# Order of the bias add, column adds and store for the last row block in the kernel's closing loop

A Trainium2 kernel in Tile, reviewed for correctness before it was run.

## The reference

~~~python
import numpy as np
import jax
import jax.numpy as jnp
def _softmax(x, axis=-1):
    return jax.nn.softmax(x, axis=axis)
def _gelu(x):
    return jax.nn.gelu(x, approximate=True)
def _silu(x):
    return jax.nn.silu(x)
def _sigmoid(x):
    return jax.nn.sigmoid(x)
def _layernorm(x, axis=-1, eps=1e-05):
    m = jnp.mean(x, axis=axis, keepdims=True)
    v = jnp.var(x, axis=axis, keepdims=True)
    return (x - m) / jnp.sqrt(v + eps)
def _scatter_add(tgt, idx, src, axis=0):
    return tgt.at[idx].add(src)
def _segment_sum(src, seg, n):
    return jax.ops.segment_sum(src, seg, n)
kernel_name = 'mk_adaln_ffn_d1_seqx_r2_a36507'
def setup_inputs(seed: int=0):
    np.random.seed(seed)
    _w = jnp.asarray
    def _rec_inputs():
        import jax
        import jax.numpy as jnp
        _rk = jax.random.key(seed)
        x = -0.000125 + 0.9999 * jax.random.normal(jax.random.fold_in(_rk, 1), (4, 1024, 1024), jnp.float32)
        _lenS = 1024 - jax.random.randint(jax.random.fold_in(_rk, 7), (4,), 0, max(1, 1024 // 4) + 1, jnp.int32)
        _lenS2 = 1024 - jax.random.randint(jax.random.fold_in(_rk, 8), (4,), 0, max(1, 1024 // 4) + 1, jnp.int32)
        fside_BxSxS_0 = -1.52775e-05 + 0.999936 * jax.random.normal(jax.random.fold_in(_rk, 11), (4, 1024, 1024), jnp.float32)
        cond_512 = -5.03954e-05 + 1.00559 * jax.random.normal(jax.random.fold_in(_rk, 12), (4, 256), jnp.float32)
        return (x, fside_BxSxS_0, cond_512)
    x, fside_BxSxS_0, cond_512 = _rec_inputs()
    def _L0_cond_setup():
        import jax, jax.numpy as jnp
        from jax import lax
        import numpy as np
        B, T, C, TD = (8, 1024, 1024, 256)
        def _bi_wkv(r, k, v, w, u, time_emb):
            tf = jax.nn.sigmoid(jnp.sum(time_emb, axis=-1))[:, None, None]
            decay = jnp.exp(-jnp.exp(w.astype(jnp.float32)))[None, :] * (0.5 + 0.5 * tf[:, :, 0])
            kf = k.astype(jnp.float32)
            vf = v.astype(jnp.float32)
            ek = jnp.exp(jnp.minimum(kf, 30.0))
            ekv = ek * vf
            def step(carry, x):
                a, b = carry
                ekv_t, ek_t = x
                a = a * decay + ekv_t
                b = b * decay + ek_t
                return ((a, b), (a, b))
            ekv_t = jnp.swapaxes(ekv, 0, 1)
            ek_t = jnp.swapaxes(ek, 0, 1)
            init = (jnp.zeros_like(decay), jnp.zeros_like(decay))
            _, (nf, df) = lax.scan(step, init, (ekv_t, ek_t))
            _, (nb, db) = lax.scan(step, init, (ekv_t, ek_t), reverse=True)
            nf = jnp.swapaxes(nf, 0, 1)
            df = jnp.swapaxes(df, 0, 1)
            nb = jnp.swapaxes(nb, 0, 1)
            db = jnp.swapaxes(db, 0, 1)
            euk = jnp.exp(jnp.minimum(u.astype(jnp.float32)[None, None, :] + kf, 30.0))
            num = nf + nb - ekv + euk * vf
            den = df + db - ek + euk
            base = jax.nn.sigmoid(r.astype(jnp.float32)) * (num / jnp.maximum(den, 1e-08))
            out = base * (0.8 + 0.2 * tf)
            return out.astype(r.dtype)
        key = jax.random.key(seed)
        ks = jax.random.split(key, 6)
        return {'r': jax.random.normal(ks[0], (B, T, C), dtype=jnp.float32), 'k': jax.random.normal(ks[1], (B, T, C), dtype=jnp.float32), 'v': jax.random.normal(ks[2], (B, T, C), dtype=jnp.float32), 'w': jax.random.normal(ks[3], (C,), dtype=jnp.float32), 'u': jax.random.normal(ks[4], (C,), dtype=jnp.float32), 'time_emb': jax.random.normal(ks[5], (B, TD), dtype=jnp.float32)}
    _L0_cond_all = _L0_cond_setup()
    _L0_cond_in = {k: v for k, v in _L0_cond_all.items() if k in ('w', 'u')}
    del _L0_cond_all
    def _L0_ffn_setup():
        import jax, jax.numpy as jnp
        import numpy as np
        def binarize_weight(w):
            alpha = jnp.mean(jnp.abs(w), axis=tuple(range(1, w.ndim)), keepdims=True)
            bw = jnp.where(w >= 0, 1.0, -1.0) * alpha
            return jax.lax.stop_gradient(bw - w) + w
        key = jax.random.key(seed)
        k1, k2, k3 = jax.random.split(key, 3)
        in_features, out_features = (1024, 1024)
        x = jax.random.normal(k1, (8, 1024, in_features), dtype=jnp.float32)
        std = np.sqrt(2.0 / out_features).astype(np.float32)
        weight = jax.random.normal(k2, (out_features, in_features), dtype=jnp.float32) * std
        bias = jax.random.normal(k3, (out_features,), dtype=jnp.float32) * 0.01
        return {'x': x, 'weight': weight, 'bias': bias}
    _L0_ffn_all = _L0_ffn_setup()
    _L0_ffn_in = {k: v for k, v in _L0_ffn_all.items() if k in ('weight', 'bias')}
    del _L0_ffn_all
    return {'x': x, 'fside_BxSxS_0': fside_BxSxS_0, 'cond_512': cond_512, 'L0_cond_w': _L0_cond_in['w'], 'L0_cond_u': _L0_cond_in['u'], 'L0_ffn_weight': _L0_ffn_in['weight'], 'L0_ffn_bias': _L0_ffn_in['bias']}
def reference(x, fside_BxSxS_0, cond_512, L0_cond_w, L0_cond_u, L0_ffn_weight, L0_ffn_bias):
    import jax
    import jax.numpy as jnp
    def _L0_cond_ref(r, k, v, w, u, time_emb):
        import jax, jax.numpy as jnp
        from jax import lax
        import numpy as np
        B, T, C, TD = (8, 1024, 1024, 256)
        def _bi_wkv(r, k, v, w, u, time_emb):
            tf = jax.nn.sigmoid(jnp.sum(time_emb, axis=-1))[:, None, None]
            decay = jnp.exp(-jnp.exp(w.astype(jnp.float32)))[None, :] * (0.5 + 0.5 * tf[:, :, 0])
            kf = k.astype(jnp.float32)
            vf = v.astype(jnp.float32)
            ek = jnp.exp(jnp.minimum(kf, 30.0))
            ekv = ek * vf
            def step(carry, x):
                a, b = carry
                ekv_t, ek_t = x
                a = a * decay + ekv_t
                b = b * decay + ek_t
                return ((a, b), (a, b))
            ekv_t = jnp.swapaxes(ekv, 0, 1)
            ek_t = jnp.swapaxes(ek, 0, 1)
            init = (jnp.zeros_like(decay), jnp.zeros_like(decay))
            _, (nf, df) = lax.scan(step, init, (ekv_t, ek_t))
            _, (nb, db) = lax.scan(step, init, (ekv_t, ek_t), reverse=True)
            nf = jnp.swapaxes(nf, 0, 1)
            df = jnp.swapaxes(df, 0, 1)
            nb = jnp.swapaxes(nb, 0, 1)
            db = jnp.swapaxes(db, 0, 1)
            euk = jnp.exp(jnp.minimum(u.astype(jnp.float32)[None, None, :] + kf, 30.0))
            num = nf + nb - ekv + euk * vf
            den = df + db - ek + euk
            base = jax.nn.sigmoid(r.astype(jnp.float32)) * (num / jnp.maximum(den, 1e-08))
            out = base * (0.8 + 0.2 * tf)
            return out.astype(r.dtype)
        return _bi_wkv(r, k, v, w, u, time_emb)
    def _L0_ffn_ref(x, weight, bias):
        import jax, jax.numpy as jnp
        import numpy as np
        def binarize_weight(w):
            alpha = jnp.mean(jnp.abs(w), axis=tuple(range(1, w.ndim)), keepdims=True)
            bw = jnp.where(w >= 0, 1.0, -1.0) * alpha
            return jax.lax.stop_gradient(bw - w) + w
        bw = binarize_weight(weight)
        return jnp.einsum('bsi,oi->bso', x, bw) + bias
    x = x + _L0_ffn_ref(_L0_cond_ref(x, fside_BxSxS_0, fside_BxSxS_0, L0_cond_w, L0_cond_u, cond_512), L0_ffn_weight, L0_ffn_bias)
    return x
_drawn_inputs = setup_inputs
def setup_inputs(seed=0):
    import zlib
    import numpy as np
    out = dict(_drawn_inputs(seed))
    spreads = {}
    factors = {'L0_ffn_bias': 6.25}
    for name, (base, spread) in spreads.items():
        noise = np.random.default_rng([zlib.crc32(name.encode()), seed]).standard_normal(out[name].shape)
        drawn = base * np.exp(spread * noise) if base else spread * noise
        out[name] = jnp.asarray(drawn.astype(out[name].dtype))
    for name, factor in factors.items():
        out[name] = (out[name] * factor).astype(out[name].dtype)
    return out
~~~

## The kernel before

This version passed the check below.

~~~python
from contextlib import ExitStack
import math
import concourse.bass as bass
import concourse.tile as tile
from concourse import mybir
from concourse.masks import make_identity
from concourse._compat import with_exitstack
F32 = mybir.dt.float32
F32R = mybir.dt.float32r
AF = mybir.ActivationFunctionType
ALU = mybir.AluOpType
AX = mybir.AxisListType
E30 = math.exp(30.0)
G_MIN = 2.0**-40
F32_MAX = 3.4028234663852886e38
@with_exitstack
def kernel_body(
    ctx: ExitStack,
    tc: tile.TileContext,
    x: bass.AP,
    kv: bass.AP,
    time_emb: bass.AP,
    w: bass.AP,
    u: bass.AP,
    weight: bass.AP,
    bias: bass.AP,
    out: bass.AP,
):
    nc = tc.nc
    P = 128
    B, T, C = x.shape
    TD = time_emb.shape[1]
    NT = T // P
    NC = C // P
    H = 512
    NH = T // H
    PER = H // P
    const = ctx.enter_context(tc.tile_pool(name="const", bufs=1))
    gpool = ctx.enter_context(tc.tile_pool(name="gpool", bufs=3 * NC - 1))
    rows = ctx.enter_context(tc.tile_pool(name="rows", bufs=2))
    gate_rows = ctx.enter_context(tc.tile_pool(name="gate_rows", bufs=4))
    resid = ctx.enter_context(tc.tile_pool(name="resid", bufs=2))
    work = ctx.enter_context(tc.tile_pool(name="work", bufs=2))
    eu_pool = ctx.enter_context(tc.tile_pool(name="eu_pool", bufs=3))
    own = ctx.enter_context(tc.tile_pool(name="own", bufs=2))
    den_pool = ctx.enter_context(tc.tile_pool(name="den_pool", bufs=3))
    num_pool = ctx.enter_context(tc.tile_pool(name="num_pool", bufs=3))
    ps_c = ctx.enter_context(tc.tile_pool(name="ps_c", bufs=1, space=bass.MemoryType.PSUM))
    ps_k = ctx.enter_context(tc.tile_pool(name="ps_k", bufs=1, space=bass.MemoryType.PSUM))
    ps_g = ctx.enter_context(tc.tile_pool(name="ps_g", bufs=1, space=bass.MemoryType.PSUM))
    ps_o = ctx.enter_context(tc.tile_pool(name="ps_o", bufs=3, space=bass.MemoryType.PSUM))
    k_rows = {}
    sg_rows = {}
    x_res = {}
    x_pairs = {}
    k_ps = {}
    sg_ps = {}
    dens = {}
    nums = {}
    eus = {}
    euks = {}
    gated = {}
    inits = {}
    prods = {}
    z_sb = {}
    turned = {}
    w_rows = {}
    def log_exp_tables():
        nc.scalar.preload_act_table_set("natural_log_exp_and_others")
    def column_block(t, g):
        b, cc = divmod(g, NC)
        return t[b, :, cc * P : (cc + 1) * P].rearrange("(n p) c -> p n c", p=P)
    def load_k(g):
        t = rows.tile([P, NT, P], F32, tag="k_rows", name=f"k_rows_{g}")
        nc.sync.dma_start(out=t, in_=column_block(kv, g))
        k_rows[g] = t
    def load_gate(g):
        t = gate_rows.tile([P, NT, P], F32, tag="sg_rows", name=f"sg_rows_{g}")
        nc.sync.dma_start(out=t, in_=column_block(x, g))
        sg_rows[g] = t
    def act_gate(g):
        nc.scalar.activation(sg_rows[g], sg_rows[g], AF.Sigmoid)
    def group(q):
        b, r = divmod(q, NH * NC)
        h, oc = divmod(r, NC)
        return b, h, oc
    def pair_of(t, q):
        b, h, oc = group(q)
        return t[b, h * H : (h + 1) * H, oc * P : (oc + 2) * P].rearrange(
            "(n p) c -> p n c", p=P
        )
    def hold(q, t):
        x_pairs[q] = t
        x_res[q], x_res[q + 1] = t[:, :, :P], t[:, :, P:]
    def stage(q):
        t = resid.tile([P, PER, 2 * P], F32, tag="x_res", name=f"staged_{q}")
        hold(q, t)
    def store(q):
        nc.sync.dma_start(out=pair_of(out, q), in_=x_pairs[q])
    def add_x(b, n):
        rows = slice(2 * n * P, 2 * (n + 1) * P)
        nc.gpsimd.dma_start(
            out=out[b, rows, :], in_=x[b, rows, :], accum_op=ALU.add, max_dma_last_dim=8192
        )
    def column(tag, *shape):
        return const.tile([P, *shape], F32, tag=tag, name=tag)
    ident = column("ident", P)
    make_identity(nc, ident)
    setup = own.tile([P, T], F32, tag="euk", name="setup")
    ub_rows = setup[: 2 * NC, :P]
    w_channels = setup[:NC, H : H + P]
    ones = setup[:B, P : 2 * P]
    emb = setup[:B, 2 * P : 2 * P + TD]
    tf_col = const.tile([B, 1], F32, tag="tf_col", name="tf_col")
    tf_diag = const.tile([B, B], F32, tag="tf_diag", name="tf_diag")
    wub = column("wub", 3, NC)
    bias_col = wub[:, 2, :]
    half = column("half", B)
    neg_s = column("neg_s", B)
    ew = column("ew", NC)
    dec0 = column("dec0", NC)
    decay = column("decay", B, NC)
    gain = column("gain", B, NC)
    inv_g = column("inv_g", B, NC)
    ln_g = column("ln_g", B, NC)
    u_g = column("u_g", B, NC)
    top = column("top", B, NC)
    floor = column("floor", B, NC)
    bank = ps_c.tile([P, H], F32, tag="bank", name="bank")
    decay_ps = bank[:, : B * NC].rearrange("p (b n) -> p b n", n=NC)
    edge = column("edge", B, NC)
    def scalars_of_batches():
        nc.vector.memset(ones, 1.0)
        nc.vector.tensor_reduce(tf_col, emb, AX.X, ALU.add)
        nc.scalar.activation(tf_col, tf_col, AF.Exp, scale=-1.0)
        nc.vector.tensor_scalar(tf_col, tf_col, 1.0, F32_MAX, ALU.add, ALU.min)
        nc.vector.reciprocal(tf_col, tf_col)
        nc.vector.tensor_scalar(tf_diag, ident[:B, :B], tf_col, None, ALU.mult)
    def spread_tf():
        tf = ps_o.tile([P, B], F32, tag="po", name="tf")
        nc.tensor.matmul(tf, ones, tf_diag, start=True, stop=True)
        return tf
    def decay_of_channels(wub_ps):
        nc.tensor.transpose(wub_ps[:, :NC], w_channels, ident[:NC, :NC])
        nc.vector.tensor_copy(wub[:, 0, :], wub_ps[:, :NC])
        nc.scalar.activation(ew, wub[:, 0, :], AF.Exp)
        nc.scalar.activation(dec0, ew, AF.Exp, scale=-1.0)
    def others_of_channels(wub_ps):
        ub = wub_ps[:, NC : 3 * NC]
        nc.tensor.transpose(ub, ub_rows, ident[: 2 * NC, : 2 * NC])
        nc.scalar.copy(wub[:, 1:, :], ub.rearrange("p (i n) -> p i n", n=NC))
    def over_batches(t):
        return t.unsqueeze(1).to_broadcast([P, B, NC])
    def scalars_of_both(tf):
        nc.vector.tensor_scalar(half, tf, 0.5, 0.5, ALU.mult, ALU.add)
        nc.vector.tensor_mul(
            decay, over_batches(dec0), half.unsqueeze(2).to_broadcast([P, B, NC])
        )
        nc.vector.tensor_copy(decay_ps, decay)
        nc.gpsimd.tensor_scalar(gain, decay, -1.0, 1.0, ALU.mult, ALU.add)
        nc.gpsimd.tensor_scalar(edge, decay, 1.0, None, ALU.add)
        nc.gpsimd.tensor_mul(gain, gain, edge)
        nc.gpsimd.tensor_scalar(gain, gain, G_MIN, None, ALU.max)
    def scalars_of_own_terms():
        nc.scalar.activation(ln_g, gain, AF.Ln)
        nc.gpsimd.tensor_sub(u_g, over_batches(wub[:, 1, :]), ln_g)
        nc.vector.reciprocal(inv_g, gain)
        nc.gpsimd.tensor_scalar(top, inv_g, E30, None, ALU.mult)
        nc.gpsimd.tensor_mul(edge, decay, inv_g)
        nc.gpsimd.tensor_scalar(floor, inv_g, 1e-8, None, ALU.mult)
    def scalars_needed_late(tf):
        nc.vector.tensor_scalar(neg_s, tf, -0.2, -0.8, ALU.mult, ALU.add)
        nc.gpsimd.tensor_scalar(neg_s, neg_s, 1.0 / C, None, ALU.mult)
    wT = const.tile([P, NC, C], F32R, tag="wT", name="wT")
    alpha = const.tile([P, NC], F32, tag="alpha", name="alpha")
    out_scale = column("out_scale", B, NC)
    shift = const.tile([P, 1], F32, tag="shift", name="shift")
    def load_weight(oc):
        wr = resid.tile([P, C], F32, tag="x_res", name=f"w_rows_{oc}")
        nc.sync.dma_start(out=wr, in_=weight[oc * P : (oc + 1) * P, :])
        w_rows[oc] = wr
    def prepare_weight(oc):
        wr = w_rows[oc]
        for h in range(NC // PER):
            tr = ps_o.tile([P, PER, P], F32, tag="po", name=f"wtr_{oc}_{h}")
            for j in range(PER):
                ic = h * PER + j
                nc.tensor.transpose(tr[:, j, :], wr[:, ic * P : (ic + 1) * P], ident)
            nc.scalar.activation(
                wT[:, h * PER : (h + 1) * PER, oc * P : (oc + 1) * P],
                tr,
                AF.Sign,
                scale=2.0**100,
                bias=shift,
            )
        nc.scalar.activation(wr, wr, AF.Abs, accum_out=alpha[:, oc : oc + 1])
    def out_scales():
        for b in range(B):
            nc.scalar.activation(
                out_scale[:, b, :], alpha, AF.Copy, scale=neg_s[:, b : b + 1]
            )
    def pe_transpose_k(g):
        kT = ps_k.tile([P, T], F32, tag="kT", name=f"kT_{g}")
        for s in range(NT):
            nc.tensor.transpose(kT[:, s * P : (s + 1) * P], k_rows[g][:, s, :], ident)
        k_ps[g] = kT
    def pe_transpose_gate(g):
        t = ps_g.tile([P, T], F32, tag="sgT", name=f"sgT_{g}")
        for s in range(NT):
            nc.tensor.transpose(t[:, s * P : (s + 1) * P], sg_rows[g][:, s, :], ident)
        sg_ps[g] = t
    def act_exponentials(g):
        b, cc = divmod(g, NC)
        den = den_pool.tile([P, T], F32, tag="den", name=f"den_{g}")
        nc.scalar.activation(den, k_ps[g], AF.Exp)
        dens[g] = den
    def act_own_exponentials(g):
        b, cc = divmod(g, NC)
        eu = eu_pool.tile([P, T], F32, tag="eu", name=f"eu_{g}")
        nc.scalar.activation(eu, k_ps[g], AF.Exp, bias=u_g[:, b, cc : cc + 1])
        eus[g] = eu
    halves = [slice(h * H, (h + 1) * H) for h in range(NH)]
    first_parts = [slice(0, H // 2), slice(H // 2, H), slice(H, T)]
    first_rows = []
    first_ps = []
    def load_first_k():
        for i, ts in enumerate(first_parts):
            t = rows.tile([P, NT, P], F32, tag="k_rows", name="k_rows_0") if i == 0 else (
                eu_pool.tile([P, NT, P], F32, tag="eu", name=f"k_rows_0_{i}")
            )
            blocks = slice(ts.start // P, ts.stop // P)
            nc.sync.dma_start(out=t[:, blocks, :], in_=column_block(kv, 0)[:, blocks, :])
            first_rows.append(t)
            if i == 0:
                nc.sync.dma_start(out=emb, in_=time_emb)
    def pe_transpose_first_k(i):
        ts = first_parts[i]
        pool, tag = (ps_k, "kT") if i == 2 else (ps_o, "po")
        t = pool.tile([P, ts.stop - ts.start], F32, tag=tag, name=f"kT_0_{i}")
        for j in range(ts.start // P, ts.stop // P):
            at = j * P - ts.start
            nc.tensor.transpose(t[:, at : at + P], first_rows[i][:, j, :], ident)
        first_ps.append(t)
    def act_first_exponentials(i):
        if i == 0:
            dens[0] = den_pool.tile([P, T], F32, tag="den", name="den_0")
        nc.scalar.activation(dens[0][:, first_parts[i]], first_ps[i], AF.Exp)
    def first_numerator(i):
        ts = first_parts[i]
        if i == 0:
            nums[0] = num_pool.tile([P, T], F32, tag="num", name="num_0")
        num = nums[0]
        nc.vector.scalar_tensor_tensor(
            num[:, ts], dens[0][:, ts], E30, first_ps[i], ALU.min, ALU.mult
        )
        nc.vector.tensor_tensor_scan(
            num[:, ts],
            decay_ps[:, 0, :1].to_broadcast([P, ts.stop - ts.start]),
            num[:, ts],
            num[:, ts.start - 1 : ts.start] if i else 0.0,
            ALU.mult,
            ALU.add,
        )
    def first_own_terms():
        eu = eu_pool.tile([P, T], F32, tag="eu", name="eu_0")
        euk = own.tile([P, T], F32, tag="euk", name="euk_0")
        eus[0], euks[0] = eu, euk
        for i, ts in enumerate(first_parts):
            nc.scalar.activation(eu[:, ts], first_ps[i], AF.Exp, bias=u_g[:, 0, :1])
            nc.vector.scalar_tensor_tensor(
                euk[:, ts], eu[:, ts], top[:, 0, :1], first_ps[i], ALU.min, ALU.mult
            )
    def pool_clamp(g):
        nc.gpsimd.tensor_scalar(dens[g], dens[g], E30, 0.0, ALU.min, ALU.max)
    def dve_numerator_terms(g):
        num = num_pool.tile([P, T], F32, tag="num", name=f"num_{g}")
        nc.vector.scalar_tensor_tensor(num, dens[g], E30, k_ps[g], ALU.min, ALU.mult)
        nums[g] = num
    def dve_own_terms(g):
        b, cc = divmod(g, NC)
        euk = own.tile([P, T], F32, tag="euk", name=f"euk_{g}")
        nc.vector.scalar_tensor_tensor(
            euk, eus[g], top[:, b, cc : cc + 1], k_ps[g], ALU.min, ALU.mult
        )
        euks[g] = euk
    def decay_row(g):
        b, cc = divmod(g, NC)
        return decay_ps[:, b, cc : cc + 1].to_broadcast([P, T])
    def forward(g, t):
        nc.vector.tensor_tensor_scan(t, decay_row(g), t, 0.0, ALU.mult, ALU.add)
    def act_edge(g, t, which):
        b, cc = divmod(g, NC)
        init = work.tile([P, 1], F32, tag=which, name=f"{which}_{g}")
        nc.scalar.activation(
            init, t[:, T - 1 :], AF.Copy, scale=edge[:, b, cc : cc + 1]
        )
        inits[g, which] = init
    def backward(g, t, which):
        back = t[:, ::-1]
        nc.vector.tensor_tensor_scan(
            back, decay_row(g), back, inits[g, which], ALU.mult, ALU.add
        )
    def dma_own_numerator(g):
        nc.gpsimd.dma_start(out=nums[g], in_=euks[g], accum_op=ALU.add)
    def dve_denominator(g, ts=slice(0, T)):
        b, cc = divmod(g, NC)
        nc.vector.scalar_tensor_tensor(
            dens[g][:, ts], eus[g][:, ts], top[:, b, cc : cc + 1], dens[g][:, ts],
            ALU.min, ALU.add,
        )
    def floor_den(g, ts=slice(0, T), engine=nc.gpsimd):
        b, cc = divmod(g, NC)
        engine.tensor_scalar(
            dens[g][:, ts], dens[g][:, ts], F32_MAX, floor[:, b, cc : cc + 1],
            ALU.min, ALU.max,
        )
    def act_log(g, ts=slice(0, T)):
        b, cc = divmod(g, NC)
        nc.scalar.activation(
            eus[g][:, ts], dens[g][:, ts], AF.Ln, scale=gain[:, b, cc : cc + 1]
        )
    def act_reciprocal(g, ts=slice(0, T)):
        b, cc = divmod(g, NC)
        rec = eus[g][:, ts]
        nc.scalar.activation(
            rec, rec, AF.Exp, scale=-1.0, bias=ln_g[:, b, cc : cc + 1]
        )
    def den_product(g, ts=slice(0, T), engine=nc.gpsimd):
        engine.tensor_mul(dens[g][:, ts], dens[g][:, ts], eus[g][:, ts])
    def num_product(g, ts=slice(0, T), engine=nc.gpsimd):
        engine.tensor_mul(nums[g][:, ts], nums[g][:, ts], eus[g][:, ts])
    def dve_newton_gate(g, ts=slice(0, T)):
        den = dens[g][:, ts]
        nc.vector.scalar_tensor_tensor(
            den, den, -2.0, sg_ps[g][:, ts], ALU.add, ALU.mult
        )
    def gated_product(g, ts=slice(0, T), engine=nc.gpsimd):
        engine.tensor_mul(nums[g][:, ts], dens[g][:, ts], nums[g][:, ts])
    def act_hi(g, h):
        t = gpool.tile([P, 2, H], F32R, tag="gated", name=f"gated_{g}_{h}")
        nc.scalar.copy(t[:, 0, :], nums[g][:, h * H : (h + 1) * H])
        gated[divmod(g, NC) + (h,)] = t
    def lo_part(g, h, engine=nc.gpsimd):
        t = gated[divmod(g, NC) + (h,)]
        engine.tensor_sub(
            t[:, 1, :], nums[g][:, h * H : (h + 1) * H], t[:, 0, :].bitcast(F32)
        )
    def pe_product(q, blocks):
        b, h, oc = group(q)
        if q not in prods:
            prods[q] = ps_o.tile([P, H], F32, tag="po", name=f"po_{q}")
        for cc in blocks:
            for i in range(2):
                nc.tensor.matmul(
                    prods[q],
                    wT[:, cc, oc * P : (oc + 1) * P],
                    gated[b, cc, h][:, i, :],
                    start=(cc == 0 and i == 0),
                    stop=(cc == NC - 1 and i == 1),
                )
    def act_scale(q):
        b, h, oc = group(q)
        one = slice(oc, oc + 1)
        z = work.tile([P, H], F32, tag="z", name=f"z_{q}")
        nc.scalar.activation(
            z, prods[q], AF.Identity, scale=out_scale[:, b, one], bias=bias_col[:, one]
        )
        z_sb[q] = z
    def pe_turn(q):
        t = ps_o.tile([P, PER, P], F32, tag="po", name=f"turned_{q}")
        for s in range(PER):
            nc.tensor.transpose(t[:, s, :], z_sb[q][:, s * P : (s + 1) * P], ident)
        turned[q] = t
    wide = {}
    x_rows = {}
    last = B - 1
    def load_x_rows(n, pool, tag):
        t = pool.tile([P, C], F32, tag=tag, name=f"x_rows_{n}")
        nc.sync.dma_start(out=t, in_=x[last, n * P : (n + 1) * P, :])
        x_rows[n] = t
    alpha_of_rows = const.tile([NC, P], F32, tag="alpha_of_rows", name="alpha_of_rows")
    alpha_dram = nc.dram_tensor("alpha_of_last", (C,), F32, kind="Internal").ap()
    def store_alpha():
        t = ps_o.tile([NC, P], F32, tag="po", name="alpha_turned")
        nc.tensor.transpose(t, out_scale[:, last, :], ident)
        nc.scalar.copy(alpha_of_rows, t)
        nc.sync.dma_start(
            out=alpha_dram.rearrange("(n p) -> n p", p=P), in_=alpha_of_rows
        )
    def load_along_rows(pool, tag, name, values):
        t = pool.tile([P, C], F32, tag=tag, name=name)
        nc.sync.dma_start(out=t, in_=values.unsqueeze(0).to_broadcast([P, C]))
        return t
    def open_wide(n, part):
        if n == 2:
            wide[2, 0] = ps_o.tile([P, H], F32, tag="po", name="wide_t")
            wide[2, 1] = bank
        elif n in (0, 3, 5):
            pool, tag = (ps_g, "sgT") if n == 3 else (ps_k, "kT")
            t = pool.tile([P, 2, H], F32, tag=tag, name=f"wide_{n}")
            wide[n, 0], wide[n, 1] = t[:, 0, :], t[:, 1, :]
        else:
            t = ps_o.tile([P, H], F32, tag="po", name=f"wide_{n}_{part}")
            wide[n, part] = t
    def pe_wide_columns(t, n, cols, blocks, ends=(0, NC - 1)):
        h, s = divmod(n, PER)
        for cc in blocks:
            for i in range(2):
                nc.tensor.matmul(
                    t,
                    gated[last, cc, h][:, i, s * P : (s + 1) * P],
                    wT[:, cc, cols],
                    start=(cc == ends[0] and i == 0),
                    stop=(cc == ends[1] and i == 1),
                )
    def pe_wide_product(n, part, blocks):
        if (n, part) not in wide:
            open_wide(n, part)
        pe_wide_columns(wide[n, part], n, columns(part), blocks)
    def columns(part):
        return slice(part * H, (part + 1) * H)
    def leave_columns(ps, n, cols):
        nc.vector.tensor_mul(ps, ps, alpha_rows[:, cols])
        xs = x_rows[n][:, cols]
        nc.vector.tensor_add(xs, xs, ps)
    def leave_wide(n, part):
        leave_columns(wide[n, part], n, columns(part))
    begun = NT - 2
    partial_ps = {}
    partials = []
    def pe_partial(part):
        t = ps_o.tile([P, H], F32, tag="po", name=f"partial_{part}")
        pe_wide_columns(t, begun, columns(part), range(NC - 3), (0, NC - 4))
        partial_ps[part] = t
    def act_partial(part):
        if part == 0:
            partials.append(resid.tile([P, C], F32, tag="x_res", name="partial"))
        nc.scalar.copy(partials[0][:, columns(part)], partial_ps[part])
    def act_leave(q):
        if q % 2 == 0:
            stage(q)
        nc.scalar.copy(x_res[q], turned[q])
        if q % 2 == 1:
            store(q - 1)
    steps = B * NC
    lag = NC + 1
    front, back = range(NC // 2), range(NC // 2, NC)
    parts = {g: [[] for _ in range(5)] for g in range(steps)}
    late = {g: [] for g in range(steps)}
    groups = NH * NC
    def pieces(qs):
        return [(q, part) for q in qs for part in (front, back)]
    def fill(g, part, items):
        for i, piece in enumerate(items):
            ahead, at = divmod(part + i, 5)
            parts[g + ahead][at].append(piece)
    for g in range(lag, 2 * NC + 1):
        q = 2 * (g - lag)
        for part, piece in (
            (0, (q, range(0, 4))), (1, (q, range(4, 7))), (2, (q, range(7, 8))),
            (2, (q + 1, range(0, 2))), (3, (q + 1, range(2, 5))), (4, (q + 1, range(5, 8))),
        ):
            parts[g][part].append(piece)
    q, g = groups, 2 * NC
    fill(g, 4, pieces(range(q, 2 * q)))
    parts[g + 1][0] = [(q, range(NC // 2, NC - 1))]
    parts[g + 1][1].insert(0, (q, range(NC - 1, NC)))
    q, g = 2 * groups, 3 * NC
    for i in range(3):
        parts[g][1 + i].append((q + i, front))
        (parts[g][2 + i] if i < 2 else parts[g + 1][0]).append((q + i, range(NC // 2, NC - 1)))
        late[g + 1].append((q + i, range(NC - 1, NC)))
    for part, piece in enumerate(pieces((q + 3, q + 4))):
        parts[g + 1][1 + part].append(piece)
    fill(g + 2, 0, pieces(range(q + 5, q + groups)))
    adds = {g: [] for g in range(steps + 1)}
    for b in range(B - 1):
        for n in range(NT // 2):
            adds[min((b + 2) * NC + 2 * n, steps)].append((b, n))
    gates = {g: (g + 1, g + 2) if g % 2 == 1 and g < steps - 1 else () for g in range(steps)}
    gates[0] = (0, 1)
    gate_loads = {g: [g + 2 if g <= NC else g + 3] for g in range(steps - 3)}
    gate_loads[NC].append(NC + 3)
    gate_loads[steps - 3] = []
    g = 3 * NC
    gates[g], gates[g + 1] = gates[g + 1], ()
    gate_loads[g] = []
    with tc.manual_schedule():
        nc.scalar.dma_start(out=w_channels, in_=w.rearrange("(n c) -> n c", c=P))
        log_exp_tables()
        load_first_k()
        for i, v in enumerate((u, bias)):
            nc.gpsimd.dma_start(
                out=ub_rows[i * NC : (i + 1) * NC, :],
                in_=v.rearrange("(n c) -> n c", c=P),
            )
        load_k(1)
        load_gate(0)
        load_gate(1)
        nc.vector.memset(shift, 2.0**-60)
        wub_ps = ps_g.tile([P, T], F32, tag="sgT", name="wub_ps")
        scalars_of_batches()
        decay_of_channels(wub_ps)
        pe_transpose_first_k(0)
        tf = spread_tf()
        act_first_exponentials(0)
        scalars_of_both(tf)
        pe_transpose_first_k(1)
        act_first_exponentials(1)
        pe_transpose_first_k(2)
        act_first_exponentials(2)
        others_of_channels(wub_ps)
        first_numerator(0)
        first_numerator(1)
        scalars_of_own_terms()
        first_numerator(2)
        first_own_terms()
        scalars_needed_late(tf)
        fresh, ready, scaled, leaving = [], [], [], []
        def product(pieces):
            for q, blocks in pieces:
                pe_product(q, blocks)
                if blocks[-1] == NC - 1:
                    fresh.append(q)
        def done():
            while fresh:
                ready.append(fresh.pop(0))
        def scale():
            while ready:
                scaled.append(ready.pop(0))
                act_scale(scaled[-1])
        def turn():
            if scaled:
                leaving.append(scaled.pop(0))
                pe_turn(leaving[-1])
        def leave():
            if leaving:
                act_leave(leaving.pop(0))
        for g in range(steps):
            b, cc = divmod(g, NC)
            final = g == steps - 1
            if g + 2 < steps:
                load_k(g + 2)
                for i in gate_loads[g]:
                    load_gate(i)
            else:
                load_x_rows(g + 2 - steps, rows, "k_rows")
                load_x_rows(g + 4 - steps, gate_rows, "sg_rows")
            if g < NC:
                load_weight(g)
            if final:
                alpha_rows = load_along_rows(den_pool, "den", "alpha_rows", alpha_dram)
            if g > 0:
                dve_denominator(g - 1)
                dma_own_numerator(g - 1)
            for i in adds[g]:
                add_x(*i)
            if final:
                done()
            scale()
            if final:
                act_partial(1)
            done()
            if g > 1:
                act_hi(g - 2, 0)
                act_hi(g - 2, 1)
            product(parts[g][0])
            if final:
                pe_wide_product(1, 1, range(NC - 3))
                pe_wide_product(2, 0, range(NC - 3))
            turn()
            if g > 0:
                floor_den(g - 1)
            if g > 0 and not adds[g]:
                act_log(g - 1)
            pool_clamp(g)
            if g > 1:
                lo_part(g - 2, 0)
                lo_part(g - 2, 1)
            product(late[g][:2])
            if late[g]:
                done()
            if g > 0:
                forward(g, nums[g])
            act_edge(g, nums[g], "edge_num")
            if g > 0 and adds[g]:
                act_log(g - 1)
            if g > 0:
                act_reciprocal(g - 1)
                den_product(g - 1)
            if g > 0:
                dve_own_terms(g)
            scale()
            done()
            leave()
            if 1 <= g <= NC:
                prepare_weight(g - 1)
            if g == NC:
                out_scales()
            if not final:
                pe_transpose_k(g + 1)
                product(late[g][2:])
                act_exponentials(g + 1)
                act_own_exponentials(g + 1)
            scale()
            product(parts[g][1])
            turn()
            if final:
                for i in ((1, 0), (1, 1), (2, 0)):
                    pe_wide_product(*i, range(NC - 3, NC - 2))
                pe_wide_product(0, 0, range(NC - 2))
            backward(g, nums[g], "edge_num")
            if final:
                dma_own_numerator(g)
            if g > 0:
                num_product(g - 1)
            forward(g, dens[g])
            act_edge(g, dens[g], "edge_den")
            leave()
            done()
            scale()
            product(parts[g][2])
            if g == steps - 2:
                pe_partial(0)
            if g > 0:
                dve_newton_gate(g - 1)
            if g > 0 and not final:
                gated_product(g - 1)
            for i in gates[g]:
                act_gate(i)
            if gates[g]:
                log_exp_tables()
            pe_transpose_gate(g)
            if g == 3 * NC - 1:
                load_gate(g + 4)
            product(parts[g][3])
            turn()
            if g == steps - 2:
                leave()
                act_partial(0)
                pe_partial(1)
            if parts[g][4]:
                done()
            product(parts[g][4])
            if g == steps - 2:
                pe_wide_product(1, 0, range(NC - 3))
            leave()
            backward(g, dens[g], "edge_den")
            if not final:
                dve_numerator_terms(g + 1)
            if g == NC:
                store_alpha()
        g = steps - 1
        for n in (begun, 4):
            load_x_rows(n, gate_rows, "sg_rows")
        for ts in halves:
            dve_denominator(g, ts)
        for ts in halves:
            floor_den(g, ts, nc.vector)
            act_log(g, ts)
        for ts in halves:
            act_reciprocal(g, ts)
        gate = num_pool.tile([P, T], F32, tag="num", name="gate_of_last")
        nc.scalar.copy(gate, sg_ps[g])
        sg_ps[g] = gate
        for i in ((0, 1), (2, 1), (3, 0), (3, 1)):
            pe_wide_product(*i, range(NC - 2))
        gated_product(g - 1, engine=nc.vector)
        for h in range(NH):
            act_hi(g - 1, h)
        for h, ts in enumerate(halves):
            den_product(g, ts, nc.vector)
            num_product(g, ts, nc.vector)
            dve_newton_gate(g, ts)
            gated_product(g, ts, nc.vector)
            act_hi(g, h)
            lo_part(g - 1, h, nc.vector)
            lo_part(g, h, nc.vector)
        for n in (5, 7):
            load_x_rows(n, eu_pool, "eu")
        bias_rows = load_along_rows(eu_pool, "eu", "bias_rows", bias)
        def add_bias(n, engine=nc.vector):
            engine.tensor_add(x_rows[n], x_rows[n], bias_rows)
        def store_rows(n, cols=slice(0, C)):
            nc.sync.dma_start(
                out=out[last, n * P : (n + 1) * P, cols], in_=x_rows[n][:, cols]
            )
        add_bias(begun, nc.gpsimd)
        nc.gpsimd.tensor_mul(partials[0], partials[0], alpha_rows)
        nc.gpsimd.tensor_add(x_rows[begun], x_rows[begun], partials[0])
        for i in adds[steps]:
            add_x(*i)
        waiting = [(n, part) for n in range(4) for part in range(2)]
        for i in waiting:
            pe_wide_product(*i, range(NC - 2, NC))
        for i in waiting:
            leave_wide(*i)
        for n, part, biased in (
            (4, 0, (0, 1)), (4, 1, (4,)), (5, 0, ()), (5, 1, (5,)), (7, 0, (2, 3)), (7, 1, (7,))
        ):
            pe_wide_product(n, part, range(NC))
            for i in ((0, 1) if part else ()) if n == 5 else (part,):
                leave_wide(n, i)
            for i in biased:
                add_bias(i)
                store_rows(i)
        for cols in (slice(0, H), slice(H, 3 * H // 2), slice(3 * H // 2, C)):
            t = ps_o.tile([P, cols.stop - cols.start], F32, tag="po", name=f"rest_{cols.start}")
            pe_wide_columns(t, begun, cols, range(NC - 3, NC), (NC - 3, NC - 1))
            leave_columns(t, begun, cols)
            store_rows(begun, cols)
_INS = [
    'x', 'fside_BxSxS_0', 'cond_512', 'L0_cond_w', 'L0_cond_u', 'L0_ffn_weight', 'L0_ffn_bias'
]
_OUTS = [((4, 1024, 1024), 'float32')]
def kernel(**inputs):
    import numpy as _np
    import concourse.bacc as _bacc
    import concourse.tile as _tile
    from concourse import mybir as _mybir
    from concourse.bass_utils import run_bass_kernel_spmd as _run
    nc = _bacc.Bacc("TRN2", target_bir_lowering=False, num_devices=1)
    arrays, args = {}, []
    for name in _INS:
        a = _np.ascontiguousarray(inputs[name])
        arrays[f"in_{name}_dram"] = a
        args.append(nc.dram_tensor(f"in_{name}_dram", a.shape, _mybir.dt.from_np(a.dtype), kind="ExternalInput").ap())
    for i, (shape, dtype) in enumerate(_OUTS):
        dt = _mybir.dt.from_np(_np.dtype(dtype))
        args.append(nc.dram_tensor(f"out_{i}_dram", shape, dt, kind="ExternalOutput").ap())
    with _tile.TileContext(nc) as tc:
        kernel_body(tc, *args)
    r = _run(nc, [arrays], core_ids=[0])
    got = tuple(r.results[0][f"out_{i}_dram"] for i in range(len(_OUTS)))
    return got[0]
~~~

## The change

The closing loop finishes the last batch's row blocks: it scales each wide product, adds it to the residual rows, adds the bias and stores. For block 7 the bias add moves ahead of its two column adds, right after block 5 is finished, while the tensor engine is still working on block 7's products. The two column adds then complete the block, so one full-width vector add leaves the chain before its store. The store keeps its place, after both halves and before the three pieces of block 6.

~~~diff
--- before.py
+++ after.py
@@ -695,16 +695,18 @@
             pe_wide_product(*i, range(NC - 2, NC))
         for i in waiting:
             leave_wide(*i)
         for n, part, biased in (
-            (4, 0, (0, 1)), (4, 1, (4,)), (5, 0, ()), (5, 1, (5,)), (7, 0, (2, 3)), (7, 1, (7,))
+            (4, 0, (0, 1)), (4, 1, (4,)), (5, 0, ()), (5, 1, (5, 7)), (7, 0, (2, 3)), (7, 1, ())
         ):
             pe_wide_product(n, part, range(NC))
             for i in ((0, 1) if part else ()) if n == 5 else (part,):
                 leave_wide(n, i)
             for i in biased:
                 add_bias(i)
-                store_rows(i)
+                if i != 7:
+                    store_rows(i)
+        store_rows(7)
         for cols in (slice(0, H), slice(H, 3 * H // 2), slice(3 * H // 2, C)):
             t = ps_o.tile([P, cols.stop - cols.start], F32, tag="po", name=f"rest_{cols.start}")
             pe_wide_columns(t, begun, cols, range(NC - 3, NC), (NC - 3, NC - 1))
             leave_columns(t, begun, cols)
~~~

## The check

The check is the build for the chip, then a run in the instruction-level simulator with its race detector on. The run must end, and the outputs must be finite and agree with the reference within bounds. The ways it can end:

A. it passes
B. a data race: two accesses to the same memory (SBUF, PSUM or DRAM) that nothing orders, a PSUM bank conflict among them
C. a semaphore race: a wait that different increments can meet, or an increment or clear that is not ordered with a wait and can change what the wait sees
D. deadlock or hang: instructions wait on each other for ever, whether the build finds the cycle, the simulator stops, or the run times out
E. NaN or inf turns up in an output or on the way
F. wrong values: finite, but they differ from the reference by more than the check allows
G. a read of memory that was never written or still holds another tile's data, or an access out of bounds
H. the build refuses the kernel: no space, an operand or instruction that the hardware rules do not allow, or a check of the builder such as low-precision accumulation
I. the chip stops the program with an error

## The review, before the run

The only instruction that changes place is the DVE `tensor_add` in `add_bias(7)`. It used to follow `leave_wide(7, 1)`. It now follows `store_rows(5)`, ahead of `leave_wide(7, 0)`.

**Operands of the moved add (least trusted place).** It reads `bias_rows` and reads and writes `x_rows[7]`.
- Both come from sync-queue loads traced before the closing loop: `for n in (5, 7): load_x_rows(n, eu_pool, "eu")`, then `load_along_rows(eu_pool, "eu", "bias_rows", bias)`.
- `eu_pool` has `bufs=3`, and these are its last three tiles. They replace the slots of eu_29, eu_30 and eu_31 in turn. No later tile claims the slot of `x_rows[7]`.
- The last uses of eu_30 are Pool's `den_product(30)` and `num_product(30)` in the final trip. The last uses of eu_31 are the DVE products before the loads. None of them waits for the closing loop.
- `bias_rows` is already needed by `add_bias(0)` two steps earlier. The moved add is now the first reader of `x_rows[7]`, so it takes the wait on that load that `leave_wide(7, 0)` used to take. The data cannot be read unwritten.

**Order on `x_rows[7]`.** The sequence is load, bias add over all 1024 columns, column add 0:512, column add 512:1024, store.
- All three adds are on DVE, and the bias add overlaps each column add on the same tile, so Tile tracks each write-after-write and read-after-write.
- `store_rows(7)` is traced after the loop. It reads the whole row, so it must wait for the second column add, and the earlier DVE work precedes that add.
- The guard `if i != 7` skips only the early store, which would have written incomplete rows.

**Counts.** Bias adds go to 0, 1, 4, 5, 7, 2, 3 on DVE, and to 6 on Pool through `add_bias(begun, nc.gpsimd)`. Each block gets exactly one.
- Stores go out as 0, 1, 4, 5, 2, 3, 7, then three pieces of 6. That is the old order on the sync queue, so the assignment of DMAs to semaphores should not move.
- The inner `for i` over parts ends before `for i in biased`, so reusing the name does no harm.

**Deadlock.** With `manual_schedule`, the engine streams follow the written order. The moved add needs two loads that sit ahead of every closing store on sync.
- It needs nothing from PE. PE's `wide_7_0` and `wide_7_1` need "po" slots freed by DVE leaves traced earlier.
- With three "po" slots, `rest_0` takes the slot of `wide_4_1`. `rest_512` and `rest_768` take those of block 7, freed by its leaves. Those leaves wait only for block 7 products and the moved add. There is no cycle.

**PSUM.** No PSUM instruction is added. `leave_wide(5, …)` still drains the `ps_k` tile, and block 7's halves sit in separate one-bank tiles (512 fp32 = 2 KiB). Moving an SBUF-only add removes no ordering between DVE and PE on a bank. Start, stop and `range(NC)` are untouched.

**Hardware rules.** The add has two fp32 SBUF inputs, both starting at partition 0 with shape [128, 1024]. The different-quadrant hang described in the Trainium skill's page "VectorE: DVE Perf Modes" does not apply. It is the same instruction that blocks 0 to 5 already use.

**Numerics.** The result changes from `(x + p) + b` to `(x + b) + p`. The terms are of ordinary size, so the difference is about one fp32 rounding. Block 6 already adds its bias before its products. `leave_columns` scales only `ps` by `alpha_rows`, so the early bias is not scaled by mistake.

**Build.** There is no new tile, pool, shape or dtype.

Chances: A 96%, B 1%, C 0.5%, D 0.8%, E 0.2%, F 0.8%, G 0.3%, H 0.3%, I 0.1%.

Forecast: A.

## The result

The version passed the check. It also gave the right result on a Trainium2 chip.

## An earlier try

An earlier version of this change gave wrong values:

~~~text
output 0 (4, 1024, 1024): relative error 8.418e-02 (under 2e-2 is asked for); farthest at (3, 958, 630): 0.8074341416358948 for -1.9307820796966553
~~~

From that version to this one:

~~~diff
--- before.py
+++ after.py
@@ -703,7 +703,9 @@
                 leave_wide(n, i)
             for i in biased:
                 add_bias(i)
-                store_rows(i)
+                if i != 7:
+                    store_rows(i)
+        store_rows(7)
         for cols in (slice(0, H), slice(H, 3 * H // 2), slice(3 * H // 2, C)):
             t = ps_o.tile([P, cols.stop - cols.start], F32, tag="po", name=f"rest_{cols.start}")
             pe_wide_columns(t, begun, cols, range(NC - 3, NC), (NC - 3, NC - 1))
~~~

## Which parts matter

Each of these was run through the same check:

- the change without its part at lines 699 to 699 (from `(4, 0, (0, 1)), (4, 1, (4,)), (5, 0, ()), (5, 1, (5,)), (7, 0, (2, 3))`) of the kernel before: passed the check
- the change without its part at lines 706 to 706 (from `store_rows(i)`) of the kernel before: gave wrong values ("output 0 (4, 1024, 1024): relative error 8.418e-02 (under 2e-2 is asked for); farthest at (3, 958, 630): 0.8074341416358948 for -1.9307820796966553")

## Why

The change moves one vector add and keeps the store where it was. It holds because the store of block 7 is still written after the last write to `x_rows[7]`.

**The store against the column adds.** This is the risky place, and the runs decide it.
- The loop couples two acts on each index in its third field: `add_bias(i)` and then `store_rows(i)`. Moving 7 to `(5, 1, (5, 7))` brings the bias forward, and without a guard it brings the store forward too.
- That store would come before `leave_wide(7, 0)` and `leave_wide(7, 1)`. Block 7 would leave as residual plus bias, with no product in it.
- The earlier try was exactly this. It gave a relative error of 8.418e-02, farthest at (3, 958, 630). Row 958 lies in block 7, since 7 × 128 = 896 and the block runs to 1023. Batch 3 is `last`.
- Leaving out the part at line 706 gives the same figures to the last digit.
- With the guard, `if i != 7` drops the early store, and `store_rows(7)` follows the loop. It reads all 1024 columns, so it must wait for both column adds.

The slip showed as wrong values and not as a race. Tile orders accesses by the order in which they are written, so a store written too early is neatly ordered before the later adds. It sends out an unfinished row, and the adds then change only the on-chip copy. No later store repaired those rows in that version.

**Bias counted once.** The vector adds go to 0, 1, 4, 5, 7, 2, 3, and the Pool add goes to block 6. The last entry became `(7, 1, ())`, so 7 is not added a second time. Leaving 7 in both entries would add the bias twice (not run).

**Order of the sum.** `leave_columns` multiplies only `ps` by `alpha_rows` and then adds it to `xs`. A bias already in `xs` is therefore not scaled. Block 6 had its bias added before its products in the kernel before, which passed.

**Data ready for the moved add.** The loads of `x_rows[7]` and `bias_rows` are written before the closing loop. In `eu_pool`, with three slots, they are the last two tiles, so nothing later claims their memory. The moved add is the first reader of `x_rows[7]`, and Tile gives it the wait on the load.

**PSUM and the other engines.** The add touches SBUF alone. The PE stream, the "po" slots and the order of stores (0, 1, 4, 5, 2, 3, 7, then block 6 in three pieces) are as before.

**The half that passed alone.** Without the part at line 699, the entry stays `(7, 1, (7,))`. The guard skips its store and `store_rows(7)` follows at once. That is the instruction order of the kernel before, and it passed. The guard together with the final `store_rows(7)` is thus harmless without the move, while the move alone is wrong.

**Not settled.** No timing is shown, so whether the shorter chain saves anything is open. The error report names one farthest element; that the fault covered all of block 7 follows from the code, not from a printed list. Keeping the early store and also storing at the end was not run. Dropping the final `store_rows(7)` while keeping the guard was not run either; by the code, nothing else writes those output rows.

## On a chip

This version also gave the right result on a Trainium2 chip, so the simulator's pass is borne out for that run; its speed there is not shown. The Trainium skill's page "VectorE: DVE Perf Modes" reports measured cases on trn2 in which a same-engine read after write saw stale bytes, with neither a semaphore nor another vector op between. By the code, `tensor_mul(ps, ps, ...)` stands between `add_bias(7)` and the first column add on `x_rows[7]`.

## The review in hindsight

The forecast of A was right. The deciding step was the one under "Order on `x_rows[7]`": it listed load, bias add, two column adds and store, and said of the guard that it "skips only the early store, which would have written incomplete rows". That is the fault of the earlier try, named from the code alone, and the run without the part at line 706 confirms it.

The count of bias adds and stores was the other useful step. It showed each block once and the sync queue's order unchanged.

One small slip: `bias_rows` is said to be needed by `add_bias(0)` "two steps earlier". `add_bias(0)` belongs to the first entry of the tuple and `add_bias(7)` to the fourth, so it is three entries earlier. The conclusion does not depend on it.

The review called the operands of the moved add the least trusted place. The runs point instead to the coupling of `add_bias(i)` with `store_rows(i)`, which it handled correctly under "Order on `x_rows[7]`" but did not rank as the place most at risk.

## What to carry to other kernels

When an item moves to another place in a table that drives a loop, list every statement the loop runs for it, not only the one meant to move; here the bias add carried a store with it. After such a move, check that each store is still written after the last write to the columns it reads. Automatic ordering follows the written order, so a store placed too early can come out as finite wrong values and need not be reported as a race. The row of the farthest element, divided by the number of rows in a block, names a block whose store to look at first.
